# A change to a kernel

A Trainium2 kernel in raw Bass. Each change is traced through the code before it is run; then its result is given, and at the end why.

## The inputs

From the reference program:

~~~python
kernel_name = 'mk_conv_seq_d2_conv_nchw512_0d2925'
_drawn_inputs = setup_inputs
def setup_inputs(seed: int = 0):
    np.random.seed(seed)
    _w = jnp.asarray
    def _rec_inputs():
        import jax
        import jax.numpy as jnp
        _gk = jax.random.key(seed)
        x = 7.22e-05 + 1 * jax.random.normal(jax.random.fold_in(_gk, 1), (4, 512, 64, 64), jnp.float32)
        return x
    x = _rec_inputs()
    def _L0_conv_setup():
        import jax, jax.numpy as jnp
        import numpy as np
        B, C, H, W = (4, 512, 64, 64)
        CI = C // 4
        key = jax.random.key(seed)
        ks = jax.random.split(key, 9)
        s = 1.0 / np.sqrt(C)
        si = 1.0 / np.sqrt(CI)
        return {'x': jax.random.normal(ks[0], (B, C, H, W), dtype=jnp.float32), 'wq': jax.random.uniform(ks[1], (CI, C), jnp.float32, -s, s), 'bq': jax.random.uniform(ks[2], (CI,), jnp.float32, -s, s), 'wk': jax.random.uniform(ks[3], (CI, C), jnp.float32, -s, s), 'bk': jax.random.uniform(ks[4], (CI,), jnp.float32, -s, s), 'wv': jax.random.uniform(ks[5], (CI, C), jnp.float32, -s, s), 'bv': jax.random.uniform(ks[6], (CI,), jnp.float32, -s, s), 'wo': jax.random.uniform(ks[7], (C, CI), jnp.float32, -si, si), 'bo': jax.random.uniform(ks[8], (C,), jnp.float32, -si, si)}
    _L0_conv_all = _L0_conv_setup()
    _L0_conv_in = {k: v for k, v in _L0_conv_all.items() if k in ('wq', 'bq', 'wk', 'bk', 'wv', 'bv', 'wo', 'bo', )}
    del _L0_conv_all
    def _L1_conv_setup():
        import jax, jax.numpy as jnp
        import numpy as np
        CB = 4
        CD = 128
        key = jax.random.key(seed)
        kx, kw = jax.random.split(key)
        x = jax.random.normal(kx, (8, 512, 128, 128), dtype=jnp.float32)
        wc = jax.random.normal(kw, (CB, CD, CD), dtype=jnp.float32) * 0.02
        return {'x': x, 'wc': wc}
    _L1_conv_all = _L1_conv_setup()
    _L1_conv_in = {k: v for k, v in _L1_conv_all.items() if k in ('wc', )}
    del _L1_conv_all
    return {
        "x": x,
        "L0_conv_wq": _L0_conv_in["wq"],
        "L0_conv_bq": _L0_conv_in["bq"],
        "L0_conv_wk": _L0_conv_in["wk"],
        "L0_conv_bk": _L0_conv_in["bk"],
        "L0_conv_wv": _L0_conv_in["wv"],
        "L0_conv_bv": _L0_conv_in["bv"],
        "L0_conv_wo": _L0_conv_in["wo"],
        "L0_conv_bo": _L0_conv_in["bo"],
        "L1_conv_wc": _L1_conv_in["wc"],
    }
def setup_inputs(seed=0):
    import zlib
    import numpy as np
    out = dict(_drawn_inputs(seed))
    spreads = {}
    factors = {'L0_conv_bq': 4.046, 'L0_conv_bk': 8.0, 'L0_conv_bv': 3.607}
    for name, (base, spread) in spreads.items():
        noise = np.random.default_rng([zlib.crc32(name.encode()), seed]).standard_normal(out[name].shape)
        drawn = base * np.exp(spread * noise) if base else spread * noise
        out[name] = jnp.asarray(drawn.astype(out[name].dtype))
    for name, factor in factors.items():
        out[name] = (out[name] * factor).astype(out[name].dtype)
    return out
~~~

## The kernel

This version passes the check below. Lines that stand in the diff are not repeated here, as marked.

~~~python
import concourse.bass as bass
from concourse import mybir
from contextlib import ExitStack
def attention_conv_kernel(nc: bass.Bass, x: bass.AP, wq: bass.AP, bq: bass.AP, wk: bass.AP,
                          bk: bass.AP, wv: bass.AP, bv: bass.AP, wo: bass.AP, bo: bass.AP,
                          wc: bass.AP, out: bass.AP):
    fp32 = mybir.dt.float32
    fp32r = mybir.dt.float32r
    ALU = mybir.AluOpType
    ACT = mybir.ActivationFunctionType
    AX = mybir.AxisListType
    B, C, H, W = x.shape
    N = H * W
    P = 128
    CT = C // P
    QC = 512
    CHUNKS = N // QC
# ... lines 18 to 24 stand in the diff
    with ctx:
        def sb(name, shape, dt=fp32):
# ... lines 27 to 88 stand in the diff
        s_ready = sem("s_ready")
        s_saved = sem("s_saved")
# ... lines 91 to 110 stand in the diff
        block = ctx.enter_context(nc.Block())
        @block.sync
        def _(sp):
# ... lines 114 to 170 stand in the diff
                if n:
                    pe.wait_ge(setup_saved, n)
                for c in range(CT):
# ... lines 174 to 241 stand in the diff
                    if ahead:
# ... lines 243 to 283 stand in the diff
                queries(g0 + 1)
# ... lines 285 to 346 stand in the diff
            pool.memset(ident[:, :], 0.0).then_inc(ident_zero, 1)
# ... lines 348 to 363 stand in the diff
                add = dve.tensor_tensor(M_sb[:, g, :], M_sb[:, g, :], ident[:, :], ALU.add)
# ... lines 365 to 391 stand in the diff
                                         in1=q_hi[:, :].bitcast(fp32), op0=ALU.add,
                                         op1=ALU.subtract).then_inc(q_lo_done, 1)
            def running_max(p, h, g):
                if h == 0:
                    dve.wait_ge(s_saved, PAIRS * g + p + 1)
                tile = s_sb[:, p, h, :]
                if p == 0 and h == 0:
                    dve.tensor_copy(max_ps[:, :], tile).then_inc(max_done, 1)
                    return
# ... lines 401 to 447 stand in the diff
                        running_max(p, h, g0)
# ... lines 449 to 457 stand in the diff
    import numpy as _np
    import concourse.bacc as _bacc
    from concourse import mybir as _mybir
    from concourse.bass_utils import run_bass_kernel_spmd as _run
    nc = _bacc.Bacc("TRN2", target_bir_lowering=False, num_devices=1)
    arrays, args = {}, []
    for name in _INS:
        a = _np.ascontiguousarray(inputs[name])
        arrays[f"in_{name}_dram"] = a
        args.append(nc.dram_tensor(f"in_{name}_dram", a.shape, _mybir.dt.from_np(a.dtype),
                                   kind="ExternalInput").ap())
    shape = tuple(inputs["x"].shape)
    out = nc.dram_tensor("out_dram", shape, _mybir.dt.float32, kind="ExternalOutput").ap()
    attention_conv_kernel(nc, *args, out)
    r = _run(nc, [arrays], core_ids=[0])
    return r.results[0]["out_dram"]
~~~

## The check

Each version is built for the chip and then run in the instruction-level simulator with its race detector on. The run must end, and the outputs must be finite and agree with the reference within bounds. A version can fail by a data race, a semaphore race, a deadlock, NaN or inf, wrong values, a read of memory that it has not written, or a refusal by the build. The simulator fills memory that was never written with NaN and refuses most reads of bytes that still belong to an earlier tile. The race detector takes semaphore waits and drains, with what follows from them, as order. Queue order serves between TensorE's matmuls and transposes, except in the row-tile case below; on another engine it does not order a compute instruction's write after an earlier compute instruction's read, whatever the distance. It also counts as data races, when nothing orders them, two engines on one PSUM bank and 32-partition quadrant, reads included; two matmuls from different row tiles of one tiling mode into one bank and quadrant; and two Pool instructions in which different Q7 cores both read or both write the same 16 partitions, the cores being counted from each operand's start partition. A wait on an engine's compute instruction covers its earlier compute instructions. Most reads of SBUF or PSUM bytes last written under another tensor's name are refused, padding included.

## Change 1, to the kernel above

~~~diff
--- before.py
+++ after.py
@@ -18,7 +18,8 @@
     PAIRS = N // P // 2
     PT = QC // P
     RING = 4
-    assert wq.shape[0] == P and wc.shape[1] == P and CHUNKS % 2 == 0
+    SPLIT_AT = PAIRS - 6
+    assert wq.shape[0] == P and wc.shape[1] == P and PAIRS == 2 * CHUNKS and PAIRS >= 8
     x_v = x.rearrange("b (c p) h w -> p b c (h w)", p=P)
     out_v = out.rearrange("b (c p) h w -> p b c (h w)", p=P)
     ctx = ExitStack()
@@ -27,62 +28,75 @@
             return ctx.enter_context(nc.sbuf_tensor(name, shape, dt))
         def sem(name):
             return ctx.enter_context(nc.semaphore(name))
-        w_nat = sb("w_nat", [P, 3, C])
-        wT = sb("wT", [P, 3, CT, P])
-        wo_sb = sb("wo_sb", [P, CT, P])
+        wT_hi = sb("wT_hi", [P, 3, CT, P], fp32r)
+        wT_lo = sb("wT_lo", [P, 3, CT, P], fp32r)
         M_sb = sb("M_sb", [P, CT, P])
         woM = sb("woM", [P, CT, P])
         bq_c = sb("bq_c", [P, 1])
         bk_c = sb("bk_c", [P, 1])
-        bv_row = sb("bv_row", [1, P])
-        bv_all = sb("bv_all", [P, P])
+        bv_c = sb("bv_c", [P, 1])
         bo_c = sb("bo_c", [P, CT])
-        boM = sb("boM", [P, CT])
+        y_bias = sb("y_bias", [P, CT])
         ident = sb("ident", [P, P])
         ones = sb("ones", [P, P])
-        x_a = sb("x_a", [P, CT, QC])
-        x_b = sb("x_b", [P, CT, QC])
+        s_sb = sb("s_sb", [P, PAIRS, 2, QC])
+        w_nat = s_sb[:, 0:2, :, :].rearrange("p a b n -> p (a b) n")
+        wo_nat = s_sb[:, 2, 0, :].rearrange("p (g c) -> p g c", g=CT)
+        x_raw = sb("x_raw", [P, CT, QC])
+        xs_hi = sb("xs_hi", [P, CT, QC], fp32r)
+        xs_lo = sb("xs_lo", [P, CT, QC], fp32r)
         k_hi = sb("k_hi", [P, N], fp32r)
         k_lo = sb("k_lo", [P, N], fp32r)
-        v_sb = sb("v_sb", [P, N // P, P])
+        v_nat = sb("v_nat", [P, PAIRS, P])
+        v_hi = sb("v_hi", [P, PAIRS, P], fp32r)
+        v_lo = sb("v_lo", [P, PAIRS, P], fp32r)
         q_hi = sb("q_hi", [P, QC], fp32r)
         q_lo = sb("q_lo", [P, QC], fp32r)
-        s_sb = sb("s_sb", [P, PAIRS, 2, QC])
-        p_sb = sb("p_sb", [P, RING, 2, QC])
+        p_nat = sb("p_nat", [P, RING, QC])
+        p_hi = sb("p_hi", [P, RING, QC], fp32r)
+        p_lo = sb("p_lo", [P, RING, QC], fp32r)
         max_sb = sb("max_sb", [P, QC])
         max_col = sb("max_col", [P, PT])
-        max_diag = sb("max_diag", [P, PT, P])
         max_all = sb("max_all", [P, QC])
         sum_sb = sb("sum_sb", [P, QC])
+        sum2_sb = sb("sum2_sb", [P, QC])
+        rsum_col = sb("rsum_col", [P, PT])
         rsum_all = sb("rsum_all", [P, QC])
+        diag = sb("diag", [P, PT, P])
         a_sb = sb("a_sb", [P, QC])
-        y_sb = sb("y_sb", [P, CT, QC])
         def bank(name, shape):
             return ctx.enter_context(nc.psum_tensor(name, shape, fp32))
         s_ps = bank("s_ps", [P, 2, 2, QC])
         pv_ps = bank("pv_ps", [P, QC])
-        maxb_ps = bank("maxb_ps", [P, QC])
+        p_ps = bank("p_ps", [P, QC])
         sum_ps = bank("sum_ps", [P, QC])
         max_ps = bank("max_ps", [P, QC])
         q_ps = s_ps[:, 0, 0, :]
         y_ps = [s_ps[:, 0, 1, :], s_ps[:, 1, 0, :], s_ps[:, 1, 1, :], s_ps[:, 0, 0, :]]
         max_t = max_ps[:, :].rearrange("p (k j) -> p k j", k=PT)
+        diag_row = diag[:, :, :].rearrange("p k j -> p (k j)")
         w_loaded = sem("w_loaded")
         consts_ready = sem("consts_ready")
         ident_zero = sem("ident_zero")
         m_ready = sem("m_ready")
         setup_ps = sem("setup_ps")
+        setup_hi = sem("setup_hi")
         setup_saved = sem("setup_saved")
-        xkv_a = sem("xkv_a")
-        xkv_b = sem("xkv_b")
+        xkv_loaded = sem("xkv_loaded")
         xq_loaded = sem("xq_loaded")
         xy_loaded = sem("xy_loaded")
         y_stored = sem("y_stored")
+        xkv_hi = sem("xkv_hi")
+        xkv_lo = sem("xkv_lo")
+        xkv_used = sem("xkv_used")
         k_ready = sem("k_ready")
         k_hi_done = sem("k_hi_done")
         k_lo_done = sem("k_lo_done")
-        v_ready = sem("v_ready")
-        v_saved = sem("v_saved")
+        v_hi_done = sem("v_hi_done")
+        v_lo_done = sem("v_lo_done")
+        v_nat_done = sem("v_nat_done")
+        xq_hi = sem("xq_hi")
+        xq_lo = sem("xq_lo")
         q_ready = sem("q_ready")
         q_hi_done = sem("q_hi_done")
         q_lo_done = sem("q_lo_done")
@@ -91,20 +105,25 @@
         max_done = sem("max_done")
         maxt_ready = sem("maxt_ready")
         maxcol_done = sem("maxcol_done")
-        diag_done = sem("diag_done")
+        maxdiag_done = sem("maxdiag_done")
         maxb_ready = sem("maxb_ready")
         maxb_saved = sem("maxb_saved")
         sub_done = sem("sub_done")
-        exp_done = sem("exp_done")
+        expn_done = sem("expn_done")
+        exps_done = sem("exps_done")
+        p_lo_done = sem("p_lo_done")
         pv_done = sem("pv_done")
         sum_done = sem("sum_done")
-        sumb_ready = sem("sumb_ready")
-        rsum_done = sem("rsum_done")
+        sum2_done = sem("sum2_done")
+        sumc_ready = sem("sumc_ready")
+        rsumcol_done = sem("rsumcol_done")
+        rsumdiag_done = sem("rsumdiag_done")
+        rsumb_ready = sem("rsumb_ready")
+        rsum_saved = sem("rsum_saved")
         a_done = sem("a_done")
-        yx_done = sem("yx_done")
         y_ready = sem("y_ready")
         y_saved = sem("y_saved")
-        SETUP_STEPS = 3 + 1 + CT + 1
+        SETUP_STEPS = 3 + CT + 1
         LOADS = 5 + 3 + CT
         LAST = PAIRS - 1
         START = 1
@@ -114,57 +133,59 @@
             sp.sem_inc(y_stored, START)
             for n, w in enumerate((wq, wk, wv)):
                 sp.dma_start(w_nat[:, n, :], w).then_inc(w_loaded, 16)
-            sp.dma_start(wo_sb[:, :, :], wo.rearrange("(g p) c -> p g c", p=P)).then_inc(w_loaded, 16)
+            sp.dma_start(wo_nat, wo.rearrange("(g p) c -> p g c", p=P)).then_inc(w_loaded, 16)
             sp.dma_start(M_sb[:, :, :], wc.rearrange("g j k -> j g k")).then_inc(w_loaded, 16)
-            sp.dma_start(bq_c[:, :], bq.rearrange("(p a) -> p a", a=1)).then_inc(w_loaded, 16)
-            sp.dma_start(bk_c[:, :], bk.rearrange("(p a) -> p a", a=1)).then_inc(w_loaded, 16)
-            sp.dma_start(bv_row[:, :], bv.rearrange("(a p) -> a p", a=1)).then_inc(w_loaded, 16)
+            for column, bias in ((bq_c, bq), (bk_c, bk), (bv_c, bv)):
+                sp.dma_start(column[:, :], bias.rearrange("(p a) -> p a", a=1)).then_inc(w_loaded, 16)
             for g in range(CT):
                 sp.dma_start(bo_c[:, g:g + 1], bo[g * P:(g + 1) * P].rearrange("(p a) -> p a", a=1))\
                   .then_inc(w_loaded, 16)
             def x_chunk(b, t):
                 return x_v[:, bass.ds(b, 1), :, bass.ds(t * QC, QC)].rearrange("p a c n -> p (a c) n")
-            def load_q(b, t, g):
-                if g is not None:
-                    sp.wait_ge(q_ready, START + g)
-                sp.dma_start(x_a[:, :, :], x_chunk(b, t)).then_inc(xq_loaded, 16)
-            def load_y(b, t, g):
-                if g is not None:
-                    sp.wait_ge(yx_done, START + g)
-                sp.dma_start(x_b[:, :, :], x_chunk(b, t)).then_inc(xy_loaded, 16)
+            def load_kv(b, n):
+                sp.dma_start(s_sb[:, 2 * n:2 * n + 2, :, :].rearrange("p a b n -> p (a b) n"),
+                             x_chunk(b, n)).then_inc(xkv_loaded, 16)
+            def load_q(b, t):
+                sp.dma_start(x_raw[:, :, :], x_chunk(b, t)).then_inc(xq_loaded, 16)
+            def load_y(b, t):
+                sp.dma_start(x_raw[:, :, :], x_chunk(b, t)).then_inc(xy_loaded, 16)
             def store(b, t, g):
                 sp.wait_ge(y_saved, START + CT * (g + 1))
                 sp.dma_start(out_v[:, bass.ds(b, 1), :, bass.ds(t * QC, QC)]
-                             .rearrange("p a c n -> p (a c) n"), y_sb[:, :, :]).then_inc(y_stored, 16)
-            with sp.Fori(0, B) as b:
+                             .rearrange("p a c n -> p (a c) n"), x_raw[:, :, :]).then_inc(y_stored, 16)
+            def image(b, last):
                 g0 = b * CHUNKS
-                sp.wait_ge(q_ready, START + g0)
-                sp.dma_start(x_a[:, :, :], x_chunk(b, 0)).then_inc(xkv_a, 16)
-                sp.wait_ge(yx_done, START + g0)
-                sp.dma_start(x_b[:, :, :], x_chunk(b, 1)).then_inc(xkv_b, 16)
-                for n in range(2, CHUNKS, 2):
-                    sp.wait_ge(v_ready, g0 + n - 1)
-                    sp.dma_start(x_a[:, :, :], x_chunk(b, n)).then_inc(xkv_a, 16)
-                    sp.wait_ge(v_ready, g0 + n)
-                    sp.dma_start(x_b[:, :, :], x_chunk(b, n + 1)).then_inc(xkv_b, 16)
-                sp.wait_ge(v_ready, g0 + CHUNKS - 1)
-                load_q(b, 0, None)
-                sp.wait_ge(v_ready, g0 + CHUNKS)
-                load_y(b, 0, None)
-                load_q(b, 1, g0 + 1)
+                sp.wait_ge(y_stored, START + 16 * g0)
+                load_q(b, 0)
+                sp.wait_ge(xq_lo, CT * (g0 + 1))
+                load_q(b, 1)
+                sp.wait_ge(xq_lo, CT * (g0 + 2))
                 with sp.Fori(0, CHUNKS - 2) as t:
                     g = g0 + t
-                    load_q(b, t + 2, g + 2)
-                    load_y(b, t + 1, g + 1)
+                    sp.wait_ge(y_stored, START + 16 * g)
+                    load_q(b, t + 2)
+                    sp.wait_ge(xq_lo, CT * (g + 3))
+                    load_y(b, t)
                     store(b, t, g)
-                load_y(b, CHUNKS - 1, g0 + CHUNKS - 1)
-                store(b, CHUNKS - 2, g0 + CHUNKS - 2)
-                store(b, CHUNKS - 1, g0 + CHUNKS - 1)
+                for t in range(CHUNKS - 2, CHUNKS):
+                    g = g0 + t
+                    sp.wait_ge(y_stored, START + 16 * g)
+                    load_y(b, t)
+                    if t == CHUNKS - 1 and not last:
+                        for n in range(CHUNKS):
+                            sp.wait_ge(exps_done, PAIRS * g + 2 * n + 2)
+                            load_kv(b + 1, n)
+                    store(b, t, g)
+            sp.wait_ge(setup_saved, SETUP_STEPS)
+            for n in range(CHUNKS):
+                load_kv(0, n)
+            with sp.Fori(0, B - 1) as b:
+                image(b, False)
+            image(B - 1, True)
             sp.wait_ge(y_stored, START + 16 * B * CHUNKS)
         @block.tensor
         def _(pe):
             pe.sem_inc(q_ready, START)
-            pe.sem_inc(yx_done, START)
             pe.wait_ge(w_loaded, 16 * LOADS)
             pe.wait_ge(consts_ready, 2)
             for n in range(3):
@@ -174,68 +195,91 @@
                     mm = pe.transpose(max_ps[:, c * P:(c + 1) * P], w_nat[:, n, c * P:(c + 1) * P],
                                       ident[:, :])
                 mm.then_inc(setup_ps, 1)
-            pe.wait_ge(setup_saved, 3)
-            pe.matmul(max_ps[:, 0:P], ones[0:1, :], bv_row[:, :], start=True, stop=True)\
-              .then_inc(setup_ps, 1)
             pe.wait_ge(m_ready, 1)
             for g in range(CT):
-                pe.wait_ge(setup_saved, 4 + g)
-                pe.matmul(max_ps[:, 0:P], wo_sb[:, g, :], M_sb[:, g, :], start=True, stop=True)\
+                pe.wait_ge(setup_saved, 3 + g)
+                pe.matmul(max_ps[:, 0:P], wo_nat[:, g, :], M_sb[:, g, :], start=True, stop=True)\
                   .then_inc(setup_ps, 1)
-            pe.wait_ge(setup_saved, 4 + CT)
+            pe.wait_ge(setup_saved, 3 + CT)
             for g in range(CT):
-                mm = pe.matmul(max_ps[:, g:g + 1], M_sb[:, g, :], bo_c[:, g:g + 1], start=True, stop=True)
+                pe.matmul(max_ps[:, g:g + 1], woM[:, g, :], bv_c[:, :], start=True, stop=False)
+                mm = pe.matmul(max_ps[:, g:g + 1], M_sb[:, g, :], bo_c[:, g:g + 1],
+                               start=False, stop=True)
             mm.then_inc(setup_ps, 1)
             pe.wait_ge(setup_saved, SETUP_STEPS)
-            def keys_values(u, n, xs):
-                pe.wait_ge(k_lo_done, START + n)
-                for c in range(CT):
-                    mm = pe.matmul(s_ps[:, u, 0, :], wT[:, 1, c, :], xs[:, c, :],
-                                   start=(c == 0), stop=(c == CT - 1))
-                mm.then_inc(k_ready, 1)
-                pe.wait_ge(v_saved, START + n)
-                for k in range(PT):
-                    for c in range(CT):
-                        mm = pe.matmul(s_ps[:, u, 1, k * P:(k + 1) * P], xs[:, c, k * P:(k + 1) * P],
-                                       wT[:, 2, c, :], start=(c == 0), stop=(c == CT - 1))
-                mm.then_inc(v_ready, 1)
+            def split_product(o, a_lo, a_hi, b_lo, b_hi, start, stop, **more):
+                pe.matmul(o, a_lo, b_hi, start=start, stop=False, **more)
+                pe.matmul(o, a_hi, b_lo, start=False, stop=False, **more)
+                return pe.matmul(o, a_hi, b_hi, start=False, stop=stop, **more)
+            def keys_values(t, n):
+                u = t % 2
+                if t >= 2:
+                    pe.wait_ge(k_lo_done, n - 1)
+                    pe.wait_ge(v_lo_done, n - 1)
+                    pe.wait_ge(v_nat_done, n - 1)
+                for c in range(CT):
+                    pe.wait_ge(xkv_lo, CT * n + c + 1)
+                    x_lo, x_hi = xs_lo[:, c, :], xs_hi[:, c, :]
+                    mm = split_product(s_ps[:, u, 0, :], wT_lo[:, 1, c, :], wT_hi[:, 1, c, :], x_lo, x_hi,
+                                       start=(c == 0), stop=(c == CT - 1))
+                    if c == CT - 1:
+                        mm.then_inc(k_ready, 1)
+                    for k in range(PT):
+                        block_k = slice(k * P, (k + 1) * P)
+                        mm = split_product(s_ps[:, u, 1, block_k], x_lo[:, block_k], x_hi[:, block_k],
+                                           wT_lo[:, 2, c, :], wT_hi[:, 2, c, :],
+                                           start=(c == 0 and k == 0), stop=(c == CT - 1),
+                                           skip_group_check=True)
+                    mm.then_inc(xkv_used, 1)
             def queries(g):
-                pe.wait_ge(xq_loaded, 16 * (g + 1))
-                for c in range(CT):
-                    mm = pe.matmul(q_ps, wT[:, 0, c, :], x_a[:, c, :], start=(c == 0), stop=(c == CT - 1))
+                for c in range(CT):
+                    pe.wait_ge(xq_lo, CT * g + c + 1)
+                    mm = split_product(q_ps, wT_lo[:, 0, c, :], wT_hi[:, 0, c, :], xs_lo[:, c, :],
+                                       xs_hi[:, c, :], start=(c == 0), stop=(c == CT - 1))
                 mm.then_inc(q_ready, 1)
             def scores(p, g):
                 if p >= 2:
                     pe.wait_ge(s_saved, PAIRS * g + p - 1)
                 for h in range(2):
-                    key = (2 * p + h) * P
-                    o = s_ps[:, p % 2, h, :]
-                    pe.matmul(o, k_lo[:, key:key + P], q_hi[:, :], start=True, stop=False)
-                    pe.matmul(o, k_hi[:, key:key + P], q_lo[:, :], start=False, stop=False)
-                    mm = pe.matmul(o, k_hi[:, key:key + P], q_hi[:, :], start=False, stop=True)
+                    keys = slice((2 * p + h) * P, (2 * p + h + 1) * P)
+                    mm = split_product(s_ps[:, p % 2, h, :], k_lo[:, keys], k_hi[:, keys],
+                                       q_lo[:, :], q_hi[:, :], start=True, stop=True)
                 mm.then_inc(s_ready, 1)
             def values(p, g):
-                pe.wait_ge(exp_done, PAIRS * g + p + 1)
-                for h in range(2):
-                    mm = pe.matmul(pv_ps[:, :], v_sb[:, 2 * p + h, :], p_sb[:, p % RING, h, :],
-                                   start=(p == 0 and h == 0), stop=(p == LAST and h == 1))
-                mm.then_inc(pv_done, 1)
+                r = p % RING
+                pe.wait_ge(expn_done, PAIRS * g + p + 1)
+                pe.matmul(pv_ps[:, :], v_nat[:, p, :], p_nat[:, r, :], start=(p == 0), stop=False)
+                pe.wait_ge(p_lo_done, PAIRS * g + p + 1)
+                split_product(pv_ps[:, :], v_lo[:, p, :], v_hi[:, p, :], p_lo[:, r, :], p_hi[:, r, :],
+                              start=False, stop=(p == LAST)).then_inc(pv_done, 1)
             def max_transpose(g):
                 pe.wait_ge(max_done, 2 * PAIRS * (g + 1))
                 for k in range(PT):
                     mm = pe.transpose(max_t[:, k, :], max_sb[:, k * P:(k + 1) * P], ident[:, :])
                 mm.then_inc(maxt_ready, 1)
             def max_broadcast(g):
-                pe.wait_ge(diag_done, g + 1)
-                pe.matmul(maxb_ps[:, :], ones[:, :], max_diag[:, :, :].rearrange("p k j -> p (k j)"),
-                          start=True, stop=True).then_inc(maxb_ready, 1)
-            def sum_broadcast(g):
-                pe.wait_ge(sum_done, 2 * PAIRS * (g + 1))
-                pe.matmul(sum_ps[:, :], ones[:, :], sum_sb[:, :], start=True, stop=True)\
-                  .then_inc(sumb_ready, 1)
-            def chunk(g, ahead, project):
+                pe.wait_ge(maxdiag_done, g + 1)
+                pe.matmul(max_ps[:, :], ones[:, :], diag_row, start=True, stop=True)\
+                  .then_inc(maxb_ready, 1)
+            def sum_columns(g):
+                pe.wait_ge(sum_done, PAIRS * (g + 1))
+                pe.wait_ge(sum2_done, PAIRS * (g + 1))
+                for k in range(PT):
+                    queries_k = slice(k * P, (k + 1) * P)
+                    pe.matmul(sum_ps[:, k:k + 1], sum_sb[:, queries_k], ones[:, 0:1],
+                              start=True, stop=False)
+                    mm = pe.matmul(sum_ps[:, k:k + 1], sum2_sb[:, queries_k], ones[:, 0:1],
+                                   start=False, stop=True)
+                mm.then_inc(sumc_ready, 1)
+            def rsum_broadcast(g):
+                pe.wait_ge(rsumdiag_done, g + 1)
+                pe.matmul(sum_ps[:, :], ones[:, :], diag_row, start=True, stop=True)\
+                  .then_inc(rsumb_ready, 1)
+            def chunk(g, ahead, project, renew):
                 if ahead:
                     pe.wait_ge(q_lo_done, g + 2)
+                    pe.wait_ge(y_saved, START + CT * g)
+                elif renew:
                     pe.wait_ge(y_saved, START + CT * g)
                 pe.wait_ge(a_done, START + g)
                 for p in range(PAIRS):
@@ -243,41 +287,44 @@
                         scores(p, g + 1)
                     if p:
                         values(p - 1, g)
+                        if renew and p % 2 == 0:
+                            keys_values(p // 2 - 1, g + 1 + p // 2 - 1)
                 if project:
                     pe.wait_ge(s_saved, PAIRS * (g + 2) - 1)
                     queries(g + 2)
                 values(LAST, g)
                 if ahead:
                     max_transpose(g + 1)
-                sum_broadcast(g)
+                sum_columns(g)
+                if renew:
+                    keys_values(CHUNKS - 1, g + CHUNKS)
+                    pe.wait_ge(k_lo_done, g + 1 + CHUNKS)
+                    pe.wait_ge(v_lo_done, g + 1 + CHUNKS)
+                    pe.wait_ge(v_nat_done, g + 1 + CHUNKS)
+                if ahead:
+                    pe.wait_ge(s_saved, PAIRS * (g + 2))
                 pe.wait_ge(xy_loaded, 16 * (g + 1))
-                if ahead:
-                    pe.wait_ge(s_saved, PAIRS * (g + 2))
-                pe.matmul(y_ps[0], M_sb[:, 0, :], x_b[:, 0, :], start=True, stop=False)
+                pe.matmul(y_ps[0], M_sb[:, 0, :], x_raw[:, 0, :], start=True, stop=False)
                 if ahead:
                     max_broadcast(g + 1)
+                pe.matmul(y_ps[1], M_sb[:, 1, :], x_raw[:, 1, :], start=True, stop=False)
+                rsum_broadcast(g)
                 if project:
                     pe.wait_ge(q_lo_done, g + 3)
-                for c in range(1, CT):
-                    mm = pe.matmul(y_ps[c], M_sb[:, c, :], x_b[:, c, :], start=True, stop=False)
-                mm.then_inc(yx_done, 1)
+                for c in range(2, CT):
+                    pe.matmul(y_ps[c], M_sb[:, c, :], x_raw[:, c, :], start=True, stop=False)
                 pe.wait_ge(a_done, START + g + 1)
                 for c in range(CT):
                     pe.matmul(y_ps[c], woM[:, c, :], a_sb[:, :], start=False, stop=True)\
                       .then_inc(y_ready, 1)
-            with pe.Fori(0, B) as b:
+            def image(b, last):
                 g0 = b * CHUNKS
-                with pe.Fori(0, CHUNKS // 2) as i:
-                    n = g0 + 2 * i
-                    pe.wait_ge(y_saved, START + CT * g0)
-                    pe.wait_ge(xkv_a, (b * (CHUNKS // 2) + i + 1) * 16)
-                    keys_values(0, n, x_a)
-                    pe.wait_ge(xkv_b, (b * (CHUNKS // 2) + i + 1) * 16)
-                    keys_values(1, n + 1, x_b)
-                pe.wait_ge(k_lo_done, START + g0 + CHUNKS)
-                pe.wait_ge(v_saved, START + g0 + CHUNKS)
+                pe.wait_ge(k_lo_done, g0 + CHUNKS)
+                pe.wait_ge(y_saved, START + CT * g0)
                 queries(g0)
                 pe.wait_ge(q_lo_done, g0 + 1)
+                pe.wait_ge(v_lo_done, g0 + CHUNKS)
+                pe.wait_ge(v_nat_done, g0 + CHUNKS)
                 for p in range(PAIRS):
                     scores(p, g0)
                 pe.wait_ge(s_saved, PAIRS * (g0 + 1) - 1)
@@ -285,62 +332,111 @@
                 max_transpose(g0)
                 max_broadcast(g0)
                 with pe.Fori(0, CHUNKS - 2) as t:
-                    chunk(g0 + t, True, True)
-                chunk(g0 + CHUNKS - 2, True, False)
-                chunk(g0 + CHUNKS - 1, False, False)
+                    chunk(g0 + t, True, True, False)
+                chunk(g0 + CHUNKS - 2, True, False, False)
+                chunk(g0 + CHUNKS - 1, False, False, not last)
+            for t in range(CHUNKS):
+                keys_values(t, t)
+            with pe.Fori(0, B - 1) as b:
+                image(b, False)
+            image(B - 1, True)
         @block.scalar
         def _(act):
             act.sem_inc(y_saved, START)
-            def keys(u, n, i):
+            def split_x_kv(t, n):
+                act.wait_ge(xkv_loaded, 16 * (n + 1))
+                for c in range(CT):
+                    if t:
+                        act.wait_ge(xkv_used, CT * (n - 1) + c + 1)
+                    act.activation(xs_hi[:, c, :], s_sb[:, 2 * t + c // 2, c % 2, :], ACT.Copy)\
+                       .then_inc(xkv_hi, 1)
+            def keys_values(t, n):
+                u = t % 2
                 act.wait_ge(k_ready, n + 1)
-                act.activation(k_hi[:, bass.ds((2 * i + u) * QC, QC)], s_ps[:, u, 0, :], ACT.Identity,
+                act.activation(k_hi[:, t * QC:(t + 1) * QC], s_ps[:, u, 0, :], ACT.Identity,
                                bias=bk_c[:, :]).then_inc(k_hi_done, 1)
+                v_blocks = s_ps[:, u, 1, :].rearrange("p (a h c) -> p a h c", h=2, c=P)
+                act.wait_ge(xkv_used, CT * (n + 1))
+                act.activation(v_hi[:, 2 * t:2 * t + 2, :], v_blocks[:, :, 1, :], ACT.Copy)\
+                   .then_inc(v_hi_done, 1)
+                act.activation(v_nat[:, 2 * t:2 * t + 2, :], v_blocks[:, :, 0, :], ACT.Copy)\
+                   .then_inc(v_nat_done, 1)
+            def split_x(c, g):
+                act.wait_ge(xq_loaded, 16 * (g + 1))
+                act.activation(xs_hi[:, c, :], x_raw[:, c, :], ACT.Copy).then_inc(xq_hi, 1)
             def queries(g):
                 act.wait_ge(q_ready, START + g + 1)
                 act.activation(q_hi[:, :], q_ps, ACT.Identity, bias=bq_c[:, :]).then_inc(q_hi_done, 1)
             def scores(p, g, over=None):
                 act.wait_ge(s_ready, PAIRS * g + p + 1)
                 if over is not None:
-                    act.wait_ge(exp_done, PAIRS * over + p + 1)
+                    act.wait_ge(exps_done, PAIRS * over + p + 1)
                 act.activation(s_sb[:, p, :, :], s_ps[:, p % 2, :, :], ACT.Copy).then_inc(s_saved, 1)
-            def exps(p, g):
+            def exp_whole(p, g):
                 act.wait_ge(sub_done, PAIRS * g + p + 1)
                 if p >= RING:
                     act.wait_ge(pv_done, PAIRS * g + p - RING + 1)
-                    act.wait_ge(sum_done, 2 * (PAIRS * g + p - RING + 1))
-                act.activation(p_sb[:, p % RING, :, :], s_sb[:, p, :, :], ACT.Exp).then_inc(exp_done, 1)
+                    act.wait_ge(sum_done, PAIRS * g + p - RING + 1)
+                act.activation(p_nat[:, p % RING, :], s_sb[:, p, 0, :], ACT.Exp).then_inc(expn_done, 1)
+            def exp_split(p, g):
+                act.activation(p_hi[:, p % RING, :], s_sb[:, p, 1, :], ACT.Exp)
+                if p:
+                    act.wait_ge(sum2_done, PAIRS * g + p)
+                act.activation(p_ps[:, :], s_sb[:, p, 1, :], ACT.Exp).then_inc(exps_done, 1)
             def max_broadcast(g):
                 act.wait_ge(maxb_ready, g + 1)
-                act.activation(max_all[:, :], maxb_ps[:, :], ACT.Copy).then_inc(maxb_saved, 1)
-            def chunk(g, ahead, project):
+                act.activation(max_all[:, :], max_ps[:, :], ACT.Copy).then_inc(maxb_saved, 1)
+            def chunk(g, ahead, project, renew):
                 for p in range(PAIRS):
-                    exps(p, g)
-                    if ahead:
-                        scores(p, g + 1, over=g)
+                    exp_whole(p, g)
+                    if ahead and p:
+                        scores(p - 1, g + 1, over=g)
+                    exp_split(p, g)
+                    if project and SPLIT_AT <= p < SPLIT_AT + CT:
+                        split_x(p - SPLIT_AT, g + 2)
+                    if renew and p % 2 == 1:
+                        t = p // 2
+                        if t:
+                            keys_values(t - 1, g + 1 + t - 1)
+                        split_x_kv(t, g + 1 + t)
+                if ahead:
+                    scores(LAST, g + 1, over=g)
                 if project:
                     queries(g + 2)
+                if renew:
+                    keys_values(CHUNKS - 1, g + CHUNKS)
                 if ahead:
                     max_broadcast(g + 1)
-                act.wait_ge(y_stored, START + 16 * g)
+                act.wait_ge(rsumb_ready, g + 1)
+                act.activation(rsum_all[:, :], sum_ps[:, :], ACT.Copy).then_inc(rsum_saved, 1)
                 for c in range(CT):
                     act.wait_ge(y_ready, CT * g + c + 1)
-                    act.activation(y_sb[:, c, :], y_ps[c], ACT.Gelu, bias=boM[:, c:c + 1])\
+                    act.activation(x_raw[:, c, :], y_ps[c], ACT.Gelu, bias=y_bias[:, c:c + 1])\
                        .then_inc(y_saved, 1)
-            act.wait_ge(setup_saved, SETUP_STEPS)
-            with act.Fori(0, B) as b:
+            def image(b, last):
                 g0 = b * CHUNKS
-                with act.Fori(0, CHUNKS // 2) as i:
-                    keys(0, g0 + 2 * i, i)
-                    keys(1, g0 + 2 * i + 1, i)
+                for c in range(CT):
+                    split_x(c, g0)
                 queries(g0)
                 for p in range(PAIRS):
                     scores(p, g0)
+                    if p < CT:
+                        split_x(p, g0 + 1)
                 queries(g0 + 1)
                 max_broadcast(g0)
                 with act.Fori(0, CHUNKS - 2) as t:
-                    chunk(g0 + t, True, True)
-                chunk(g0 + CHUNKS - 2, True, False)
-                chunk(g0 + CHUNKS - 1, False, False)
+                    chunk(g0 + t, True, True, False)
+                chunk(g0 + CHUNKS - 2, True, False, False)
+                chunk(g0 + CHUNKS - 1, False, False, not last)
+            act.wait_ge(setup_saved, SETUP_STEPS)
+            for t in range(CHUNKS):
+                split_x_kv(t, t)
+                if t:
+                    keys_values(t - 1, t - 1)
+            keys_values(CHUNKS - 1, CHUNKS - 1)
+            with act.Fori(0, B - 1) as b:
+                image(b, False)
+            image(B - 1, True)
         @block.gpsimd
         def _(pool):
             pool.memset(ones[:, :], 1.0).then_inc(consts_ready, 1)
@@ -348,16 +444,30 @@
             pool.wait_ge(ident_zero, 1)
             pool.affine_select(out=ident[:, :], in_=ident[:, :], compare_op=ALU.not_equal, fill=1.0,
                                base=0, pattern=[[-1, P]], channel_multiplier=1).then_inc(consts_ready, 1)
-            with pool.Fori(0, B * CHUNKS) as g:
+            def split_x(c, g):
+                pool.wait_ge(xq_hi, CT * g + c + 1)
+                pool.tensor_tensor(xs_lo[:, c, :], x_raw[:, c, :], xs_hi[:, c, :].bitcast(fp32),
+                                   ALU.subtract).then_inc(xq_lo, 1)
+            def chunk(g, project):
                 pool.wait_ge(maxb_saved, g + 1)
                 for p in range(PAIRS):
                     pool.tensor_tensor(s_sb[:, p, :, :], s_sb[:, p, :, :],
                                        max_all[:, None, :].broadcast_to([P, 2, QC]), ALU.subtract)\
                         .then_inc(sub_done, 1)
+                    if project and SPLIT_AT <= p < SPLIT_AT + CT:
+                        split_x(p - SPLIT_AT, g + 2)
+            with pool.Fori(0, B) as b:
+                g0 = b * CHUNKS
+                for g in (g0, g0 + 1):
+                    for c in range(CT):
+                        split_x(c, g)
+                with pool.Fori(0, CHUNKS - 2) as t:
+                    chunk(g0 + t, True)
+                chunk(g0 + CHUNKS - 2, False)
+                chunk(g0 + CHUNKS - 1, False)
         @block.vector
         def _(dve):
-            for free in (k_lo_done, v_saved, a_done):
-                dve.sem_inc(free, START)
+            dve.sem_inc(a_done, START)
             dve.wait_ge(consts_ready, 2)
             dve.wait_ge(w_loaded, 16 * LOADS)
             for g in range(CT):
@@ -365,27 +475,34 @@
             add.then_inc(m_ready, 1)
             for n in range(3):
                 dve.wait_ge(setup_ps, n + 1)
-                dve.tensor_copy(wT[:, n, :, :].rearrange("p c o -> p (c o)"), max_ps[:, :])\
-                   .then_inc(setup_saved, 1)
-            dve.wait_ge(setup_ps, 4)
-            dve.tensor_copy(bv_all[:, :], max_ps[:, 0:P]).then_inc(setup_saved, 1)
+                hi = wT_hi[:, n, :, :].rearrange("p c o -> p (c o)")
+                dve.tensor_copy(hi, max_ps[:, :]).then_inc(setup_hi, 1)
+                dve.wait_ge(setup_hi, n + 1)
+                dve.tensor_tensor(wT_lo[:, n, :, :].rearrange("p c o -> p (c o)"), max_ps[:, :],
+                                  hi.bitcast(fp32), ALU.subtract).then_inc(setup_saved, 1)
             for g in range(CT):
-                dve.wait_ge(setup_ps, 5 + g)
+                dve.wait_ge(setup_ps, 4 + g)
                 dve.tensor_copy(woM[:, g, :], max_ps[:, 0:P]).then_inc(setup_saved, 1)
-            dve.wait_ge(setup_ps, 5 + CT)
-            dve.tensor_copy(boM[:, :], max_ps[:, 0:CT]).then_inc(setup_saved, 1)
-            dve.wait_ge(setup_saved, SETUP_STEPS)
-            def keys(u, n, i):
+            dve.wait_ge(setup_ps, 4 + CT)
+            dve.tensor_copy(y_bias[:, :], max_ps[:, 0:CT]).then_inc(setup_saved, 1)
+            def split_x_kv(t, n):
+                for c in range(CT):
+                    dve.wait_ge(xkv_hi, CT * n + c + 1)
+                    dve.tensor_tensor(xs_lo[:, c, :], s_sb[:, 2 * t + c // 2, c % 2, :],
+                                      xs_hi[:, c, :].bitcast(fp32), ALU.subtract).then_inc(xkv_lo, 1)
+            def keys_values(t, n):
+                u = t % 2
                 dve.wait_ge(k_hi_done, n + 1)
-                cols = bass.ds((2 * i + u) * QC, QC)
+                cols = slice(t * QC, (t + 1) * QC)
                 dve.scalar_tensor_tensor(out=k_lo[:, cols], in0=s_ps[:, u, 0, :], scalar=bk_c[:, :],
                                          in1=k_hi[:, cols].bitcast(fp32), op0=ALU.add,
                                          op1=ALU.subtract).then_inc(k_lo_done, 1)
-            def values(u, n, i):
-                dve.wait_ge(v_ready, n + 1)
-                dve.tensor_tensor(v_sb[:, bass.ds((2 * i + u) * PT, PT), :],
-                                  s_ps[:, u, 1, :].rearrange("p (k c) -> p k c", k=PT),
-                                  bv_all[:, None, :].broadcast_to([P, PT, P]), ALU.add).then_inc(v_saved, 1)
+                dve.wait_ge(v_hi_done, n + 1)
+                dve.wait_ge(v_nat_done, n + 1)
+                v_blocks = s_ps[:, u, 1, :].rearrange("p (a h c) -> p a h c", h=2, c=P)
+                dve.tensor_tensor(v_lo[:, 2 * t:2 * t + 2, :], v_blocks[:, :, 1, :],
+                                  v_hi[:, 2 * t:2 * t + 2, :].bitcast(fp32), ALU.subtract)\
+                   .then_inc(v_lo_done, 1)
             def queries(g):
                 dve.wait_ge(q_hi_done, g + 1)
                 dve.scalar_tensor_tensor(out=q_lo[:, :], in0=q_ps, scalar=bq_c[:, :],
@@ -401,47 +518,75 @@
                 dve.wait_ge(max_done, 2 * (PAIRS * g + p) + h)
                 to = max_sb if (p == LAST and h == 1) else max_ps
                 dve.tensor_tensor(to[:, :], tile, max_ps[:, :], ALU.max).then_inc(max_done, 1)
-            def running_sum(p, h, g):
-                if h == 0:
-                    dve.wait_ge(exp_done, PAIRS * g + p + 1)
-                tile = p_sb[:, p % RING, h, :]
-                if p == 0 and h == 0:
+            def sum_whole(p, g):
+                dve.wait_ge(expn_done, PAIRS * g + p + 1)
+                tile = p_nat[:, p % RING, :]
+                if p == 0:
                     dve.tensor_copy(sum_ps[:, :], tile).then_inc(sum_done, 1)
                     return
-                dve.wait_ge(sum_done, 2 * (PAIRS * g + p) + h)
-                to = sum_sb if (p == LAST and h == 1) else sum_ps
+                dve.wait_ge(sum_done, PAIRS * g + p)
+                to = sum_sb if p == LAST else sum_ps
                 dve.tensor_tensor(to[:, :], tile, sum_ps[:, :], ALU.add).then_inc(sum_done, 1)
+            def rest_of_split(p, g):
+                dve.wait_ge(exps_done, PAIRS * g + p + 1)
+                if p >= RING:
+                    dve.wait_ge(pv_done, PAIRS * g + p - RING + 1)
+                dve.tensor_tensor(p_lo[:, p % RING, :], p_ps[:, :], p_hi[:, p % RING, :].bitcast(fp32),
+                                  ALU.subtract).then_inc(p_lo_done, 1)
+            def sum_split(p, g):
+                if p == 0:
+                    dve.tensor_copy(sum2_sb[:, :], p_ps[:, :]).then_inc(sum2_done, 1)
+                    return
+                dve.wait_ge(sum2_done, PAIRS * g + p)
+                dve.tensor_tensor(sum2_sb[:, :], p_ps[:, :], sum2_sb[:, :], ALU.add)\
+                   .then_inc(sum2_done, 1)
+            def to_diagonal(column, done):
+                dve.tensor_tensor(diag[:, :, :], ident[:, None, :].broadcast_to([P, PT, P]),
+                                  column[:, :, None].broadcast_to([P, PT, P]), ALU.mult)\
+                   .then_inc(done, 1)
             def max_columns(g):
                 dve.wait_ge(maxt_ready, g + 1)
                 dve.tensor_reduce(max_col[:, :], max_t, AX.X, ALU.max).then_inc(maxcol_done, 1)
                 dve.wait_ge(maxcol_done, g + 1)
-                for k in range(PT):
-                    put = dve.tensor_scalar(max_diag[:, k, :], ident[:, :], max_col[:, k:k + 1], None,
-                                            ALU.mult)
-                put.then_inc(diag_done, 1)
+                to_diagonal(max_col, maxdiag_done)
+            def rsum_columns(g, ahead):
+                dve.wait_ge(sumc_ready, g + 1)
+                dve.reciprocal(rsum_col[:, :], sum_ps[:, 0:PT]).then_inc(rsumcol_done, 1)
+                dve.wait_ge(rsumcol_done, g + 1)
+                if ahead:
+                    dve.wait_ge(maxb_ready, g + 2)
+                to_diagonal(rsum_col, rsumdiag_done)
             def normalise(g):
-                dve.wait_ge(sumb_ready, g + 1)
-                dve.reciprocal(rsum_all[:, :], sum_ps[:, :]).then_inc(rsum_done, 1)
-                dve.wait_ge(rsum_done, g + 1)
+                dve.wait_ge(rsum_saved, g + 1)
                 dve.wait_ge(pv_done, PAIRS * (g + 1))
                 dve.tensor_tensor(a_sb[:, :], pv_ps[:, :], rsum_all[:, :], ALU.mult).then_inc(a_done, 1)
-            def chunk(g, ahead, project):
+            def chunk(g, ahead, project, renew):
                 for p in range(PAIRS):
-                    for h in range(2):
-                        running_sum(p, h, g)
-                        if ahead:
-                            running_max(p, h, g + 1)
+                    sum_whole(p, g)
+                    if ahead and p:
+                        running_max(p - 1, 0, g + 1)
+                    rest_of_split(p, g)
+                    if ahead and p:
+                        running_max(p - 1, 1, g + 1)
+                    sum_split(p, g)
+                    if renew and p % 2 == 1:
+                        t = p // 2
+                        if t:
+                            keys_values(t - 1, g + 1 + t - 1)
+                        split_x_kv(t, g + 1 + t)
+                if ahead:
+                    running_max(LAST, 0, g + 1)
+                    running_max(LAST, 1, g + 1)
                 if project:
                     queries(g + 2)
                 if ahead:
                     max_columns(g + 1)
+                if renew:
+                    keys_values(CHUNKS - 1, g + CHUNKS)
+                rsum_columns(g, ahead)
                 normalise(g)
-            with dve.Fori(0, B) as b:
+            def image(b, last):
                 g0 = b * CHUNKS
-                with dve.Fori(0, CHUNKS // 2) as i:
-                    for u in range(2):
-                        keys(u, g0 + 2 * i + u, i)
-                        values(u, g0 + 2 * i + u, i)
                 queries(g0)
                 for p in range(PAIRS):
                     for h in range(2):
@@ -449,9 +594,17 @@
                 queries(g0 + 1)
                 max_columns(g0)
                 with dve.Fori(0, CHUNKS - 2) as t:
-                    chunk(g0 + t, True, True)
-                chunk(g0 + CHUNKS - 2, True, False)
-                chunk(g0 + CHUNKS - 1, False, False)
+                    chunk(g0 + t, True, True, False)
+                chunk(g0 + CHUNKS - 2, True, False, False)
+                chunk(g0 + CHUNKS - 1, False, False, not last)
+            for t in range(CHUNKS):
+                split_x_kv(t, t)
+                if t:
+                    keys_values(t - 1, t - 1)
+            keys_values(CHUNKS - 1, CHUNKS - 1)
+            with dve.Fori(0, B - 1) as b:
+                image(b, False)
+            image(B - 1, True)
 _INS = ["x", "L0_conv_wq", "L0_conv_bq", "L0_conv_wk", "L0_conv_bk", "L0_conv_wv", "L0_conv_bv",
         "L0_conv_wo", "L0_conv_bo", "L1_conv_wc"]
 def kernel(**inputs):
~~~

### Trace

1. The hunks in order.
- Header: SPLIT_AT = 10 (PAIRS 16, CHUNKS 8), new assert.
- Buffers: wT, x and v split into fp32r hi/lo parts; `w_nat`, `wo_nat` become views of `s_sb`; one `x_raw` replaces x_a, x_b and y_sb; `diag`, `sum2_sb`, `rsum_col` are new; PSUM `maxb_ps` becomes `p_ps`.
- Semaphores: `xkv_a`/`xkv_b` become one `xkv_loaded`; `yx_done` goes; xkv_hi/lo/used, v_*_done, xq_hi/lo, exps_done, rsum* come in.
- SP: `load_kv` into `s_sb` rows; load_q, load_y and store share `x_raw`.
- PE: split products, `renew`, sums by columns.
- ACT: splits, two exps per pair, copies of max and rsum.
- Pool: `xs_lo` for queries, subtractions.
- DVE: lo parts, two sums, diagonals.

2. Space, bytes per partition: wT 12288, M and woM 4096, ident and ones 1024, s_sb 65536, x_raw and xs 24576, k 32768, v 24576, q 4096, p 24576, seven 2048-byte tensors 14336. The sum is 207872; small columns add about 224 even when rounded up to 32 each, giving 208096. The Trainium skill gives about 208 KiB usable, 212992. It fits. PSUM is 4+1+1+1+1 = 8 banks.

3. Operands. `p_ps` is written by ACT in fp32 and read by DVE as the only PSUM tensor input. Pool touches only SBUF. `w_nat` is read under the name s_sb, which the DMA wrote. `load_kv(0, n)` waits for `setup_saved` = SETUP_STEPS = 8 (3+4+1), after all reads of the views. `v_ps` groups use `start=(c == 0 and k == 0)`: the first matmul clears the bank's bits, and blocks k=1..3 then overwrite on first touch. That agrees with the PSUM page of the Trainium skill.

4. Algebra. v loses its bias; `y_bias` gets woM·bv plus M·bo, valid because the probabilities sum to one. Sum columns give one total per query; reciprocal, diagonal and a ones matmul broadcast it. v_blocks "(a h c)" puts block 2p in v_nat and 2p+1 in v_hi/v_lo, matching s_sb halves 0 and 1. Values are consistent.

5. Is the p ring safe? `exp_whole(p)` for p=4 waits pv_done and sum_done for p=0; PE's values(0) had waited `p_lo_done`, so DVE's read of p_hi[0] is also over. For p=0 of g, ACT has passed y_ready of g-1, behind all values. `p_ps` at p=0 has no sum2_done wait, but ACT passed `rsumb_ready` for g-1, which follows PE's `sum2_done` wait. At p=5 it waits sum2_done 16g+5, covering both DVE reads of pair 4. Closed.

6. Does the delayed score save deadlock? At ACT p=5, scores(4) needs s_ready 5 in that chunk; PE issues scores(4) before values(3), while scores(4) needs s_saved 3, saved at ACT p=3. PE values(3) needs p_lo_done 4: DVE's running_max(2,0) needs s_saved 3, available, then exps_done 4 from ACT p=3. No cycle.

7. `x_raw`. For t=0: load_q of g+2 waits y_stored 1+16g; ACT splits at p=10..13; Pool raises xq_lo to 4(g+3); load_y follows; PE multiplies; ACT writes Gelu over column c after y_ready, issued behind all x_raw reads; store waits y_saved. One transfer is in flight on xq_loaded, xy_loaded and y_stored at a time. Closed.

8. max_ps and diag. maxb is read by ACT before it copies rsum; DVE's normalise waits rsum_saved before the next running_max. rsum's diagonal waits maxb_ready g+2 before overwriting the max diagonal. The last image's last chunk has no y_saved wait, yet PE's values wait expn_done, which ACT raises after the earlier Gelu. Closed.

9. `renew`: are v rows overwritten while in use? PE does values(2t+1) before keys_values(t) at p=2t+2. ACT waits `xkv_used` 4(n+1) before writing v_hi and v_nat rows 2t, 2t+1, and DVE follows v_hi_done. k is free since scores have ended. s_sb rows 2n, 2n+1 are reloaded after exps_done 16g+2n+2. Closed.

10. `xkv_loaded`. At the start SP runs
`for n in range(CHUNKS): load_kv(0, n)`
with no wait between the eight transfers, each `.then_inc(xkv_loaded, 16)`. ACT waits `act.wait_ge(xkv_loaded, 16 * (n + 1))` and reads rows 2n and 2n+1: thresholds 16, 32, ..., 128. Is 16 reached only by transfer 0? All eight may be in flight. The DMA page of the Trainium skill says that a transfer's up to 16 engines add 1 each as they finish, that completion is not FIFO per issuing engine, and that a wait for 16(k+1) on a shared semaphore can pass before transfer k has landed. So 16 can be met by, say, 12 engines of transfer 0 and 4 of transfer 1, and row 0 or 1 read too soon.

11. Does any other line serialise them? ACT's own waits come after the issue; SP never waits on xkv_loaded. The removed code alternated xkv_a and xkv_b, with a `v_ready` wait between refills, so each semaphore had one transfer open. That gate is gone.

12. The later renewals: SP waits exps_done 16g+2n+2 before load n, which does not require load n-1 to have landed. For example, load 1 needs exps_done 16g+4, and ACT reaches exp 3 only after split_x_kv(0), which waits load 0. There ACT's p=1 wait comes before the exps of p=2 and 3, so load n is issued after load n-1 was seen. The renewals are therefore ordered; the open case is the prologue alone.

13. `w_loaded` also collects many transfers, but its only waits are for the total 16·LOADS, which all must meet. It is sound.

14. Weighing. Space, banks, ring, x_raw and renewal all close. The one opening is the prologue: eight unordered DMA increments on one semaphore with intermediate waits, a wait that different increments can meet. It stands before any image runs. A detector that treated one queue's transfers as completing in order would let it through, but the stated orders are only waits and drains. A semaphore race is the forecast; a data race on s_sb is its other face.

Verdict before the run: it fails with a semaphore race (chance of passing: 24 in 100).

### Result

The version failed with a semaphore race.

~~~text
SemaphoreRace: Activation (I-3406) waits for semaphore $107 xkv_loaded >= 16, which can be met by SP (I-66) (incremented it to 16) and also by SP (I-73) (incremented it to 128): on hardware the wait may pass after either.
~~~

## Trying a fix

Step 10 found it: SP I-66 and I-73 are the first and eighth prologue `load_kv` transfers on `xkv_loaded` ($107), totals 16 and 128; Activation I-3406 waits for 16. Each prologue load needs the preceding total before issue. Step 12 shows the renewals already ordered.

~~~diff
--- before.py
+++ after.py
@@ -179,4 +179,6 @@
             sp.wait_ge(setup_saved, SETUP_STEPS)
             for n in range(CHUNKS):
+                if n:
+                    sp.wait_ge(xkv_loaded, 16 * n)
                 load_kv(0, n)
             with sp.Fori(0, B - 1) as b:
~~~

Load n now starts after the total 16n has landed, so its increments follow all those counted by the wait for load n-1. Renewal load 0 follows ACT's wait for 128. The added wait depends only on transfers SP has already issued, so it adds no cycle, and it needs no space or new semaphore. The remaining risk is a hidden fault in the large rewrite, in PSUM groups, ring reuse or values; the recounted orders close. Chance of passing: 85 in 100.

The patched version passed the check.

The pass confirms that holding each prologue load until the preceding total is reached removes the race, and that no second fault was behind it; the patched version was not run on a chip. The patch cures the fault but adds more order than needed: the eight prologue loads can no longer be in flight together, which one semaphore per chunk would allow. The rest of the change stays, and the renewals needed no edit.

## Why change 1 failed

The deciding rule is on the DMA page of the Trainium skill: up to 16 engines finish independently, and two transfers in flight on one semaphore can fill a count before the first has landed. Among transfers on one semaphore, an increment that a wait did not count is safe only if it is ordered after that wait or after the increments that it counted.

The earlier kernel used `xkv_a` and `xkv_b` and, within an image, put a `v_ready` wait before each refill, so each had one transfer open.

By the skill page a chip could split stale bytes into `xs_hi`; not run.

The trace in hindsight. Step 10 decided it, and step 11 rightly found no serialising wait.

The conclusion of step 12 holds, but its first sentence is false and its own example refutes it: the `exps_done` wait before load n does require that load n-1 has landed. Step 13 recounts: LOADS is 5+3+4 = 12, with 3+1+1+3+4 = 12 transfers.

Step 3 is false in a name: "`v_ps` groups". The kernel has no such tensor; the blocks lie in `s_ps[:, u, 1, :]`. Its point about the start flag stands. Step 1 miscounts in "two exps per pair": each pair takes three `ACT.Exp` activations, one in `exp_whole` and two in `exp_split`. The space total of step 2, 207872 + 224 = 208096, recounts.

The message settles the doubt in step 14 about same-queue transfers: they are not taken as completing in order. The patched version passed, so no second fault was hidden from the check.

To carry over. When a change merges alternating DMA semaphores into one, or issues several loads ahead, check for each intermediate wait that every transfer it does not count is issued after that wait, or after all the transfers that it counts have landed. Several transfers may be open together if the wait counts them all. Otherwise wait only for the total or use one semaphore per slot.
